# A change to a kernel

A Trainium2 kernel in raw Bass. Each change is traced through the code before it is run; then its result is given, and at the end why.

## The inputs

From the reference program:

~~~python
kernel_name = 'mk_recurrent_d1_jaxref_r8_1aa4d4'
_drawn_inputs = setup_inputs
def setup_inputs(seed: int=0):
    np.random.seed(seed)
    _w = jnp.asarray
    def _L0_attn_setup():
        import jax, jax.numpy as jnp
        import numpy as np
        DIM = 128
        DIM_HEADS = 128
        HEADS = 8
        DHEAD = DIM_HEADS // HEADS
        EPS = 1e-06
        def _l2norm(t, axis=-1):
            n = jnp.sqrt(jnp.sum(t * t, axis=axis, keepdims=True))
            return t / jnp.maximum(n, 1e-12)
        key = jax.random.key(seed)
        k1, k2, k3 = jax.random.split(key, 3)
        x = jax.random.normal(k1, (8, 512, DIM), dtype=jnp.float32)
        norm_weight = jnp.ones((DIM,), dtype=jnp.float32)
        w_qkv = jax.random.normal(k2, (3 * DIM_HEADS, DIM), dtype=jnp.float32) * (1.0 / np.sqrt(DIM))
        temperature = jnp.zeros((HEADS, 1, 1), dtype=jnp.float32)
        w_out = jax.random.normal(k3, (DIM, DIM_HEADS), dtype=jnp.float32) * (1.0 / np.sqrt(DIM_HEADS))
        return {'x': x, 'norm_weight': norm_weight, 'w_qkv': w_qkv, 'temperature': temperature, 'w_out': w_out}
    _L0_attn_in = _L0_attn_setup()
    def _L0_ffn_setup():
        import jax, jax.numpy as jnp
        import numpy as np
        B, S, D, E, F = (2, 256, 128, 8, 512)
        key = jax.random.key(seed)
        ks = jax.random.split(key, 4)
        return {'hidden_states': jax.random.normal(ks[0], (B, S, D), dtype=jnp.float32), 'Wr': jax.random.normal(ks[1], (D, E), dtype=jnp.float32) * (1.0 / np.sqrt(D)), 'W1': jax.random.normal(ks[2], (E, D, F), dtype=jnp.float32) * (1.0 / np.sqrt(D)), 'b1': jnp.zeros((E, F), dtype=jnp.float32), 'W2': jax.random.normal(ks[3], (E, F, D), dtype=jnp.float32) * (1.0 / np.sqrt(F)), 'b2': jnp.zeros((E, D), dtype=jnp.float32)}
    _L0_ffn_in = _L0_ffn_setup()
    _d = {'L0_attn_x': _L0_attn_in['x'], 'L0_attn_norm_weight': _L0_attn_in['norm_weight'], 'L0_attn_w_qkv': _L0_attn_in['w_qkv'], 'L0_attn_temperature': _L0_attn_in['temperature'], 'L0_attn_w_out': _L0_attn_in['w_out'], 'L0_ffn_Wr': _L0_ffn_in['Wr'], 'L0_ffn_W1': _L0_ffn_in['W1'], 'L0_ffn_b1': _L0_ffn_in['b1'], 'L0_ffn_W2': _L0_ffn_in['W2'], 'L0_ffn_b2': _L0_ffn_in['b2']}
    _x0 = _d['L0_attn_x']
    _d['L0_attn_x'] = jax.random.normal(jax.random.fold_in(jax.random.key(seed), 1), (2, 1024, 128), dtype=_x0.dtype)
    del _x0
    return _d
def setup_inputs(seed=0):
    import zlib
    import numpy as np
    out = dict(_drawn_inputs(seed))
    spreads = {'L0_attn_norm_weight': (1.0, 0.6),
     'L0_attn_temperature': (0.0, 2.0),
     'L0_ffn_b1': (0.0, 0.8),
     'L0_ffn_b2': (0.0, 0.8)}
    factors = {}
    for name, (base, spread) in spreads.items():
        noise = np.random.default_rng([zlib.crc32(name.encode()), seed]).standard_normal(out[name].shape)
        drawn = base * np.exp(spread * noise) if base else spread * noise
        out[name] = jnp.asarray(drawn.astype(out[name].dtype))
    for name, factor in factors.items():
        out[name] = (out[name] * factor).astype(out[name].dtype)
    return out
~~~

## The kernel

This version passes the check below. Parts that the changes do not touch are left out, as marked.

~~~python
from contextlib import ExitStack
import concourse.bass as bass
from concourse import mybir
F32 = mybir.dt.float32
BF16 = mybir.dt.bfloat16
I32 = mybir.dt.int32
ALU = mybir.AluOpType
ACT = mybir.ActivationFunctionType
AX_X = mybir.AxisListType.X
At = bass.IndirectOffsetOnAxis
P = 128
NB = 2
NJ = 16
JB = NJ // NB
T = P * NJ
E = 8
F = 512
FC = F // P
# ... lines 19 to 25 stand in the diff
NORM_FLOOR = 1e-12
OUTSIDE = -1e30
NOWHERE = 4 * T
def build(nc, x, norm_w, w_qkv, temperature, w_out, w_r, w1, b1, w2, b2, out):
    x_v = x.rearrange("b (p j) d -> b p j d", p=P)
    out_v = out.rearrange("b n d -> (b n) d")
    rows = nc.dram_tensor("token_rows", (T, ROW), F32).ap()
    rows_v = rows.rearrange("(b p j) r -> b p j r", b=NB, p=P)
    with ExitStack() as ctx:
        def sb(name, shape, dt=F32):
            return ctx.enter_context(nc.sbuf_tensor(name, shape, dt))
        def bank(name):
            return ctx.enter_context(nc.psum_tensor(name, [P, 512], F32))
        def sem(name):
            return ctx.enter_context(nc.semaphore(name))
        ident = sb("ident", [P, P])
        ones = sb("ones", [P, P])
        ones_bf = sb("ones_bf", [P, P], BF16)
        before = sb("before", [P, P], BF16)
        head_gap = sb("head_gap", [P, P])
        head_rows = sb("head_rows", [E, P])
        slot_iota = sb("slot_iota", [P, P], BF16)
        tile_iota = sb("tile_iota", [P, NT])
# ... lines 49 to 67 stand in the diff
        xr = sb("xr", [P, NJ, P])
        xnT = sb("xnT", [P, NJ * P])
        lmax = sb("lmax", [P, NJ])
        is_max = sb("is_max", [P, NJ, E])
        best = sb("best", [P, NJ])
        chosen = sb("chosen", [P, NJ + 1, E], BF16)
# ... lines 74 to 90 stand in the diff
        late = sb("late", [P, NT])
        token1 = sb("token1", [P, NT])
        from_row = sb("from_row", [P, NT], I32)
        to_row = sb("to_row", [P, NT], I32)
        et = sb("et", [1, NT, E - 1])
        ef = sb("ef", [1, NT])
        w_at = sb("w_at", [1, NT], I32)
        b_at = sb("b_at", [1, NT], I32)
        wqkT = sb("wqkT", [P, 2 * P])
        woutT = sb("woutT", [P, P])
        gram = sb("gram", [P, NB, P])
        gw = sb("gw", [P, NB, 2 * P])
        prod = sb("prod", [P, NB, 2 * P])
        n2 = sb("n2", [P, 4])
        nr = sb("nr", [P, 4])
        ni = sb("ni", [P, 4])
        nt_ = sb("nt_", [P, 4])
        etemp = sb("etemp", [P, 1])
        qscale = sb("qscale", [P, NB])
        kdiag = sb("kdiag", [P, NB, P])
        sim = sb("sim", [P, NB, P])
        simq = sb("simq", [P, NB, P])
        smax = sb("smax", [P, NB])
        prob = sb("prob", [P, NB, P])
        psumA = sb("psumA", [P, NB])
        pinv = sb("pinv", [P, NB])
        att = sb("att", [P, NB, P])
        mid = sb("mid", [P, NB, P])
        mat = sb("mat", [P, NB * P])
# ... lines 120 to 126 stand in the diff
        th = [sb(f"th{i}", [P, P]) for i in range(2)]
        qs = sb("qs", [P, P])
        us = sb("us", [P, P])
        banks = [bank(f"bank{i}") for i in range(8)]
        h_ps, hT_ps, xT_ps, y_ps, s_ps = banks[0:2], banks[2:4], banks[4], banks[5], banks[6]
        logits_ps = banks[4][:, 0:NJ * E].rearrange("p (j e) -> p j e", e=E)
        rank_ps = banks[5][:, 0:(NJ + 1) * E].rearrange("p (j e) -> p j e", e=E)
        slots_ps = banks[6][:, 0:2 * NT].rearrange("p (g t) -> p g t", g=2)
        wT_ps = banks[7]
        gram_ps = banks[7][:, 0:NB * P].rearrange("p (b c) -> p b c", b=NB)
        gw_ps = banks[0][:, :].rearrange("p (b c) -> p b c", b=NB)
        sim_ps = banks[1][:, 0:NB * P].rearrange("p (b c) -> p b c", b=NB)
        norm_ps = banks[2][:, 0:4]
        krow_ps = banks[3][:, 0:NB * P].rearrange("p (b c) -> p b c", b=NB)
        temp_ps = banks[2][:, 8:9]
        mid_ps = banks[2][:, 0:NB * P].rearrange("p (b c) -> p b c", b=NB)
        mat_ps = banks[3][:, 0:NB * P].rearrange("p (b c) -> p b c", b=NB)
# ... lines 144 to 157 stand in the diff
        scalars_ready, from_ready, to_ready, tables_ready = (
            sem("scalars_ready"), sem("from_ready"), sem("to_ready"), sem("tables_ready"))
        wT_done, wT_ready, temp_done = sem("wT_done"), sem("wT_ready"), sem("temp_done")
        gram_done, gram_ready, gw_done, gw_ready = sem("gram_done"), sem("gram_ready"), sem("gw_done"), sem("gw_ready")
        prod_ready, norm_done, n2_ready, nroot_ready = sem("prod_ready"), sem("norm_done"), sem("n2_ready"), sem("nroot_ready")
        etemp_ready, kdiag_ready, krow_done = sem("etemp_ready"), sem("kdiag_ready"), sem("krow_done")
        sim_ready, prob_ready, att_ready = sem("sim_ready"), sem("prob_ready"), sem("att_ready")
        mid_done, mid_ready, mat_done, mat_ready = sem("mid_done"), sem("mid_ready"), sem("mat_done"), sem("mat_ready")
        xn_ready, xT_done, xT_ready = sem("xn_ready"), sem("xT_done"), sem("xT_ready")
        h_done, h_ready, hT_done, gelu_ready = sem("h_done"), sem("h_ready"), sem("hT_done"), sem("gelu_ready")
        s_done, s0_ready, s_ready = sem("s_done"), sem("s0_ready"), sem("s_ready")
        y_done, z_ready, tanh_ready = sem("y_done"), sem("z_ready"), sem("tanh_ready")
        q_done, u_done, o_ready = sem("q_done"), sem("u_done"), sem("o_ready")
        def need(eng, semaphore, value):
            if not isinstance(value, int) or value > 0:
                eng.wait_ge(semaphore, value)
        biases = bs[:].rearrange("p e f -> p (e f)")
        def offsets(engine, table, most):
            return nc.values_load_multi_w_load_instructions(
                table[0:1, :], engines=[engine], min_val=0, max_val=most,
                skip_runtime_bounds_check_because="an expert is 0 to 7 by its construction")[1]
        block = ctx.enter_context(nc.Block())
        @block.sync
        def _(sp):
            for b in range(NB):
                sp.dma_start(xe[:, b * JB:(b + 1) * JB, 0:P], x_v[b]).then_inc(x_in[b], 16)
# ... lines 184 to 196 stand in the diff
        @block.gpsimd
        def _(pool):
            steps = [0]
            def link(ins):
                steps[0] += 1
                ins.then_inc(pool_step, 1)
                pool.wait_ge(pool_step, steps[0])
            g = nc.gpsimd
            link(g.memset(ones[:], 1.0))
# ... lines 206 to 212 stand in the diff
            g.iota(slot_iota[:], [[1, P]], base=0, channel_multiplier=0, allow_small_or_imprecise_dtypes=True)
# ... lines 214 to 221 stand in the diff
            link(g.memset(head_gap[:], 0.0))
            gap = head_gap[:].rearrange("p (h i) -> p h i", i=DH)
            link(g.affine_select(out=gap, in_=gap, compare_op=ALU.is_ge, fill=OUTSIDE, base=0,
# ... lines 225 to 238 stand in the diff
            pool.wait_ge(rows_out, 16 * NB)
            pool.wait_ge(from_ready, 1)
            for k in range(NT):
                if k >= 2:
                    pool.wait_ge(row_in[k % 2], 16 * (k // 2))
                g.indirect_dma_start(xg[:, k, :], None, rows, At(ap=from_row[:, k:k + 1], axis=0)
                                     ).then_inc(row_in[k % 2], 16)
            pool.wait_ge(to_ready, 1)
            for k in range(NT):
                pool.wait_ge(o_ready, k + 1)
                g.indirect_dma_start(out_v, At(ap=to_row[:, k:k + 1], axis=0), xg[:, k, 0:P], None,
                                     bounds_check=T - 1, oob_is_err=False).then_inc(result_out, 16)
            pool.wait_ge(result_out, 16 * NT)
        @block.vector
        def _(dve):
            v = nc.vector
            steps = [0]
            def link(ins):
# ... lines 257 to 262 stand in the diff
                    dve.wait_ge(x_in[j // JB], 16)
# ... lines 264 to 272 stand in the diff
            dve.wait_ge(var_ready, 1)
            dve.wait_ge(root_ready, 1)
            link(v.reciprocal(rs[:], rs[:]))
            link(v.tensor_tensor(rt[:], rs[:], rs[:], ALU.mult))
            link(v.tensor_tensor(rt[:], rt[:], v12[:], ALU.mult))
# ... lines 278 to 332 stand in the diff
                                 tile_start[:].unsqueeze(2).to_broadcast([1, NT, E - 1]), ALU.is_le))
            link(v.tensor_reduce(ef[:], et[:], AX_X, ALU.add))
            v.tensor_scalar(w_at[:], ef[:], float(F), None, ALU.mult)
            v.tensor_scalar(b_at[:], ef[:], float(F + P), None, ALU.mult).then_inc(tables_ready, 1)
            link(v.tensor_scalar(late[:], token1[:], 0.0, float(NOWHERE), ALU.is_equal, ALU.mult))
            link(v.tensor_tensor(token1[:], late[:], token1[:], ALU.add))
            v.tensor_scalar(to_row[:], token1[:], -1.0, None, ALU.add).then_inc(to_ready, 1)
            dve.wait_ge(norm_done, 1)
            v.tensor_scalar(n2[:], norm_ps, 0.0, None, ALU.max).then_inc(n2_ready, 1)
            dve.wait_ge(n2_ready, 1)
            dve.wait_ge(nroot_ready, 1)
            link(v.tensor_scalar(nr[:], nr[:], NORM_FLOOR, None, ALU.max))
            link(v.reciprocal(ni[:], nr[:]))
            link(v.tensor_tensor(nt_[:], n2[:], ni[:], ALU.mult))
            link(v.tensor_tensor(nt_[:], nt_[:], nr[:], ALU.add))
            link(v.tensor_scalar(nt_[:], nt_[:], 0.5, NORM_FLOOR, ALU.mult, ALU.max))
            link(v.reciprocal(ni[:], nt_[:]))
            dve.wait_ge(etemp_ready, 1)
            v.tensor_scalar(qscale[:], ni[:, 0:NB], etemp[:, 0:1], None, ALU.mult)
            for b in range(NB):
                last = v.tensor_scalar(kdiag[:, b, :], ident[:], ni[:, NB + b:NB + b + 1], None, ALU.mult)
            last.then_inc(kdiag_ready, 1)
            dve.wait_ge(kdiag_ready, 1)
            for b in range(NB):
                last = v.tensor_scalar(simq[:, b, :], sim_ps[:, b, :], qscale[:, b:b + 1], None, ALU.mult)
            link(last)
            dve.wait_ge(krow_done, 1)
            link(v.tensor_tensor(sim[:], simq[:], krow_ps, ALU.mult))
            link(v.tensor_tensor(sim[:], sim[:], head_gap[:].unsqueeze(1).to_broadcast([P, NB, P]), ALU.add))
            link(v.tensor_reduce(smax[:], sim[:], AX_X, ALU.max))
            v.tensor_scalar(smax[:], smax[:], -1.0, None, ALU.mult).then_inc(sim_ready, 1)
            dve.wait_ge(prob_ready, 1)
            link(v.reciprocal(pinv[:], psumA[:]))
# ... lines 366 to 377 stand in the diff
                v.tensor_tensor(hs[odd][:], h_ps[odd][:], biases[:, bass.ds(b_off[k], F)], ALU.add).then_inc(h_ready, 1)
            def attention(k):
                dve.wait_ge(s0_ready, k + 1)
                row = xg[:, bass.ds(k, 1), :].rearrange("p a r -> p (a r)")
                acc = sg[:, bass.ds(k, 1), :].rearrange("p a r -> p (a r)")
                v.scalar_tensor_tensor(out=acc, in0=s_ps[:, P:2 * P], scalar=row[:, RB:RB + 1], in1=acc,
                                       op0=ALU.mult, op1=ALU.add).then_inc(s_ready, 1)
            def ffn_out(k, odd):
                dve.wait_ge(y_done, k + 1)
                v.tensor_tensor(zs[odd][:], y_ps[:, 0:P], biases[:, bass.ds(b_off[k] + F, P)], ALU.add).then_inc(z_ready, 1)
            def gate(k, odd):
                dve.wait_ge(tanh_ready, k + 1)
                need(dve, u_done, k)
                v.scalar_tensor_tensor(out=qs[:], in0=th[odd][:], scalar=1.0, in1=zs[odd][:],
                                       op0=ALU.add, op1=ALU.mult).then_inc(q_done, 1)
            def times_attention(k):
                acc = sg[:, bass.ds(k, 1), :].rearrange("p a r -> p (a r)")
                dve.wait_ge(q_done, k + 1)
                dve.wait_ge(s_ready, k + 1)
                need(dve, o_ready, k)
                v.tensor_tensor(us[:], qs[:], acc, ALU.mult).then_inc(u_done, 1)
            def add_x(k):
                row = xg[:, bass.ds(k, 1), :].rearrange("p a r -> p (a r)")
                dve.wait_ge(u_done, k + 1)
                v.tensor_tensor(row[:, 0:P], us[:], row[:, 0:P], ALU.add).then_inc(o_ready, 1)
            def turn(i, odd, first=0, last=NT - 1):
                def on(k):
                    return not isinstance(i, int) or 0 <= k < NT
                if on(i + 1):
# ... lines 407 to 446 stand in the diff
            a.activation(nr[:], n2[:], ACT.Sqrt).then_inc(nroot_ready, 1)
            act.wait_ge(sim_ready, 1)
            for b in range(NB):
                last = a.activation(prob[:, b, :], sim[:, b, :], ACT.Exp, bias=smax[:, b:b + 1],
                                    accum_out=psumA[:, b:b + 1])
            last.then_inc(prob_ready, 1)
            act.wait_ge(mid_done, 1)
            a.activation(mid[:], mid_ps, ACT.Copy).then_inc(mid_ready, 1)
# ... lines 455 to 464 stand in the diff
                             scale=xg[:, bass.ds(k, 1), RA:RA + 1].rearrange("p a r -> p (a r)")
                             ).then_inc(s0_ready, 1)
            def gelu(k, odd):
                act.wait_ge(hT_done, k + 1)
                need(act, y_done, k - 1)
                a.activation(gs[odd][:], hT_ps[odd][:], ACT.Gelu).then_inc(gelu_ready, 1)
            def tanh(k, odd):
                act.wait_ge(z_ready, k + 1)
                need(act, q_done, k - 1)
                a.activation(th[odd][:], zs[odd][:], ACT.Tanh,
                             scale=xg[:, bass.ds(k, 1), HALF_P:HALF_P + 1].rearrange("p a r -> p (a r)")
                             ).then_inc(tanh_ready, 1)
            def turn(i, odd):
# ... lines 478 to 527 stand in the diff
            last.then_inc(gw_done, 1)
            pe.wait_ge(tags_ready, 1)
            for j in range(NJ):
                pe.wait_ge(in_slot_ready, j + 1)
                last = t.matmul(slots_ps, in_slot[:, j, :], tagged[:, j, :, :], start=(j == 0), stop=(j == NJ - 1))
            last.then_inc(slots_done, 1)
            pe.wait_ge(gw_ready, 1)
# ... lines 535 to 541 stand in the diff
                                    ones[:, 0:1], start=True, stop=True)
            last.then_inc(norm_done, 1)
            pe.wait_ge(kdiag_ready, 1)
            for b in range(NB):
                last = t.matmul(krow_ps[:, b, :], ones[:], kdiag[:, b, :], start=True, stop=True)
            last.then_inc(krow_done, 1)
            pe.wait_ge(att_ready, 1)
            for b in range(NB):
                last = t.matmul(mid_ps[:, b, :], att[:, b, :], woutT[:], start=True, stop=True)
            last.then_inc(mid_done, 1)
            pe.wait_ge(mid_ready, 1)
            for b in range(NB):
                last = t.matmul(mat_ps[:, b, :], wqkv[:, 2, :], mid[:, b, :], start=True, stop=True)
            last.then_inc(mat_done, 1)
            def transpose_x(k, odd):
                pe.wait_ge(xn_ready, k + 1)
                need(pe, xT_ready, k)
                t.transpose(xT_ps[:, 0:P], xns[odd][:], ident[:]).then_inc(xT_done, 1)
# ... lines 560 to 570 stand in the diff
                for c in range(FC):
                    last = t.transpose(hT_ps[odd][:, c * P:(c + 1) * P], hs[odd][:, c * P:(c + 1) * P], ident[:])
                last.then_inc(hT_done, 1)
            def product2(k, odd):
                pe.wait_ge(gelu_ready, k + 1)
                need(pe, z_ready, k)
                for c in range(FC):
                    last = t.matmul(y_ps[:, 0:P], gs[odd][:, c * P:(c + 1) * P], w2s[:, bass.ds(w_off[k] + c * P, P)],
                                    start=(c == 0), stop=(c == FC - 1))
                last.then_inc(y_done, 1)
            def turn(i, odd):
                def on(k):
                    return not isinstance(i, int) or 0 <= k < NT
                if on(i + 2):
# ... lines 585 to 600 stand in the diff
        'L0_ffn_Wr', 'L0_ffn_W1', 'L0_ffn_b1', 'L0_ffn_W2', 'L0_ffn_b2']
_OUTS = [((2, 1024, 128), 'float32')]
def kernel(**inputs):
    import numpy as _np
    import concourse.bacc as _bacc
    from concourse import mybir as _mybir
    from concourse.bass_utils import run_bass_kernel_spmd as _run
    nc = _bacc.Bacc("TRN2", target_bir_lowering=False, num_devices=1)
    arrays, args = {}, []
    for name in _INS:
        a = _np.ascontiguousarray(inputs[name])
        arrays[f"in_{name}_dram"] = a
        args.append(nc.dram_tensor(f"in_{name}_dram", a.shape, _mybir.dt.from_np(a.dtype), kind="ExternalInput").ap())
    for i, (shape, dtype) in enumerate(_OUTS):
        dt = _mybir.dt.from_np(_np.dtype(dtype))
        args.append(nc.dram_tensor(f"out_{i}_dram", shape, dt, kind="ExternalOutput").ap())
# ... lines 617 to 620 left out
~~~

## The check

Each version is built for the chip and then run in the instruction-level simulator with its race detector on. The run must end, and the outputs must be finite and agree with the reference within bounds. A version can fail by a data race, a semaphore race, a deadlock, NaN or inf, wrong values, a read of memory that it has not written, or a refusal by the build. The simulator fills memory that was never written with NaN and refuses most reads of bytes that still belong to an earlier tile.

## Change 1, to the kernel above

~~~diff
--- before.py
+++ after.py
@@ -19,7 +19,7 @@
 NT = T // P + E - 1
 DH = 16
 SHIFT = 7
-MEAN, RSTD, RA, RB, HALF_P = P, P + 1, P + 2, P + 3, P + 4
+SHIFTED, RSTD, RA, RB, HALF_P = P, P + 1, P + 2, P + 3, P + 4
 ROW = P + 8
 LN_EPS = 1e-5
 RMS_EPS = 1e-6
@@ -49,19 +49,23 @@
         tile_start = sb("tile_start", [1, NT])
         rev_e = sb("rev_e", [P, E])
         earlier_e = sb("earlier_e", [P, E, E])
-        id_p = sb("id_p", [P, 1])
+        id_p = sb("id_p", [P, NB])
         id_j = sb("id_j", [P, NJ])
+        expert_row = sb("expert_row", [E, E, P])
         xe = sb("xe", [P, NJ, ROW])
         wqkv = sb("wqkv", [P, 3, P])
         wout = sb("wout", [P, P])
         nw = sb("nw", [P, 1])
         temp = sb("temp", [E, 1])
         wr = sb("wr", [P, E])
+        be = sb("be", [E, F + P])
         w1s = sb("w1s", [P, E * F])
         w2s = sb("w2s", [P, E * F])
         bs = sb("bs", [P, E, F + P])
         stats = sb("stats", [P, NJ, 6])
+        mv = sb("mv", [P, NJ, 2])
         v12 = sb("v12", [P, 2, NJ])
+        shift = sb("shift", [P, 2, NJ])
         rs = sb("rs", [P, 2, NJ])
         rt = sb("rt", [P, 2, NJ])
         xn = sb("xn", [P, NJ, P])
@@ -74,17 +78,14 @@
         below = sb("below", [P, NJ, E])
         expo = sb("expo", [P, NJ, E])
         psum_e = sb("psum_e", [P, NJ])
-        half_p = sb("half_p", [P, NJ])
+        p_max = sb("p_max", [P, NJ])
         rfac = sb("rfac", [P, NJ])
         tiles_i = sb("tiles_i", [P, 2, E], I32)
-        tiles_f = sb("tiles_f", [P, E])
         ee = sb("ee", [P, E, E])
         base = sb("base", [P, E])
         place = sb("place", [P, NJ, E])
-        pos = sb("pos", [P, NJ])
         pos_i = sb("pos_i", [P, NJ], I32)
         ab_i = sb("ab_i", [P, 2, NJ], I32)
-        ab = sb("ab", [P, 2, NJ])
         in_tile = sb("in_tile", [P, NJ, NT], BF16)
         tagged = sb("tagged", [P, NJ, 2, NT], BF16)
         in_slot = sb("in_slot", [P, NJ, P], BF16)
@@ -120,7 +121,7 @@
         xg = sb("xg", [P, NT, ROW])
         sg = sb("sg", [P, NT, P])
         xns = [sb(f"xns{i}", [P, P]) for i in range(2)]
-        xTs = [sb(f"xTs{i}", [P, P]) for i in range(2)]
+        xTs = [sb(f"xTs{i}", [P, P]) for i in range(4)]
         hs = [sb(f"hs{i}", [P, F]) for i in range(2)]
         gs = [sb(f"gs{i}", [P, F]) for i in range(2)]
         zs = [sb(f"zs{i}", [P, P]) for i in range(2)]
@@ -144,14 +145,16 @@
         x_in = [sem(f"x_in{b}") for b in range(NB)]
         att_w_in = sem("att_w_in")
         wr_in = sem("wr_in")
-        w1_in, w2_in, b1_in, b2_in = sem("w1_in"), sem("w2_in"), sem("b1_in"), sem("b2_in")
+        w1_in, w2_in, b_in = sem("w1_in"), sem("w2_in"), sem("b_in")
+        bias_ps, bias2_ps, bias_kept = sem("bias_ps"), sem("bias2_ps"), sem("bias_kept")
         rows_out = sem("rows_out")
         row_in = [sem(f"row_in{i}") for i in range(2)]
         result_out = sem("result_out")
         pool_step, dve_step = sem("pool_step"), sem("dve_step")
         const_ready = sem("const_ready")
         var_ready, root_ready, rs_ready = sem("var_ready"), sem("root_ready"), sem("rs_ready")
-        xn_tok, xr_tok, xT_tok_ps, xT_tok = sem("xn_tok"), sem("xr_tok"), sem("xT_tok_ps"), sem("xT_tok")
+        xT_tok_ps, shift_ready, warm = sem("xT_tok_ps"), sem("shift_ready"), sem("warm")
+        xn_tok, xr_tok, xT_tok = ([sem(f"{n}{i}") for i in range(2)] for n in ("xn_tok", "xr_tok", "xT_tok"))
         logits_done, below_ready, expo_ready = sem("logits_done"), sem("below_ready"), sem("expo_ready")
         chosen_ready, rank_done, tags_ready = sem("chosen_ready"), sem("rank_done"), sem("tags_ready")
         in_slot_ready, slots_done = sem("in_slot_ready"), sem("slots_done")
@@ -184,13 +187,9 @@
             sp.dma_start(wr[:], w_r).then_inc(wr_in, 16)
             sp.dma_start(wqkv[:], w_qkv.rearrange("(s o) c -> o s c", s=3)).then_inc(att_w_in, 16)
             sp.dma_start(wout[:], w_out).then_inc(att_w_in, 16)
-            sp.dma_start(nw[:], norm_w.rearrange("(c a) -> c a", a=1)).then_inc(att_w_in, 16)
-            sp.dma_start(temp[:], temperature.rearrange("h a b -> h (a b)")).then_inc(att_w_in, 16)
             sp.dma_start(w1s[:].rearrange("d (e f) -> d e f", e=E), w1.rearrange("e d f -> d e f")).then_inc(w1_in, 16)
-            sp.dma_start(bs[:, :, 0:F], b1.partition_broadcast(P)).then_inc(b1_in, 16)
             sp.dma_start(w2s[:].rearrange("f (e c d) -> f e c d", e=E, c=FC),
                          w2.rearrange("e (c f) d -> f e c d", c=FC)).then_inc(w2_in, 16)
-            sp.dma_start(bs[:, :, F:F + P], b2.partition_broadcast(P)).then_inc(b2_in, 16)
             sp.wait_ge(scalars_ready, 1)
             for b in range(NB):
                 sp.dma_start(rows_v[b], xe[:, b * JB:(b + 1) * JB, :]).then_inc(rows_out, 16)
@@ -206,7 +205,7 @@
             link(g.affine_select(out=ident[:], in_=ones[:], compare_op=ALU.is_equal, fill=0.0, base=0,
                                  pattern=[[-1, P]], channel_multiplier=1))
             g.memset(ones_bf[:], 1.0)
-            g.memset(xe[:, :, MEAN:ROW], 0.0)
+            g.memset(xe[:, :, SHIFTED:ROW], 0.0)
             g.memset(chosen[:, NJ:NJ + 1, :], 0.0)
             g.affine_select(out=before[:], in_=ones[:], compare_op=ALU.is_gt, fill=0.0, base=0,
                             pattern=[[1, P]], channel_multiplier=-1)
@@ -214,8 +213,8 @@
             g.iota(tile_iota[:], [[1, NT]], base=0, channel_multiplier=0, allow_small_or_imprecise_dtypes=True)
             g.iota(tile_start[:], [[P, NT]], base=0, channel_multiplier=0, allow_small_or_imprecise_dtypes=True)
             g.iota(rev_e[:], [[-1, E]], base=E, channel_multiplier=0, allow_small_or_imprecise_dtypes=True)
-            g.iota(id_p[:], [[0, 1]], base=0, channel_multiplier=JB, allow_small_or_imprecise_dtypes=True)
-            g.iota(id_j[:], [[P, NB], [1, JB]], base=1, channel_multiplier=0, allow_small_or_imprecise_dtypes=True)
+            g.iota(id_p[:], [[T // NB, NB]], base=0, channel_multiplier=JB, allow_small_or_imprecise_dtypes=True)
+            g.iota(id_j[:], [[0, NB], [1, JB]], base=1, channel_multiplier=0, allow_small_or_imprecise_dtypes=True)
             link(g.memset(earlier_e[:], float(P)))
             g.affine_select(out=earlier_e[:], in_=earlier_e[:], compare_op=ALU.is_gt, fill=0.0, base=0,
                             pattern=[[1, E], [-1, E]], channel_multiplier=0)
@@ -225,14 +224,18 @@
                                  pattern=[[-DH, E], [0, DH]], channel_multiplier=1))
             link(g.affine_select(out=gap, in_=gap, compare_op=ALU.is_ge, fill=OUTSIDE, base=DH - 1,
                                  pattern=[[DH, E], [0, DH]], channel_multiplier=-1))
+            link(g.affine_select(out=expert_row[:], in_=ones[0:E, :].unsqueeze(1).to_broadcast([E, E, P]),
+                                 compare_op=ALU.is_equal, fill=0.0, base=0, pattern=[[-1, E], [0, P]],
+                                 channel_multiplier=1))
             hr = head_rows[:].rearrange("p (h i) -> p h i", i=DH)
             g.affine_select(out=hr, in_=ones[0:E, :].rearrange("p (h i) -> p h i", i=DH), compare_op=ALU.is_equal,
                             fill=0.0, base=0, pattern=[[-1, E], [0, DH]], channel_multiplier=1
                             ).then_inc(const_ready, 1)
             pool.wait_ge(rs_ready, 1)
-            for j in range(NJ):
-                g.tensor_scalar(xr[:, j, :], xe[:, j, 0:P], xe[:, j, MEAN:MEAN + 1], rs[:, 1, j:j + 1],
-                                ALU.subtract, ALU.mult).then_inc(xr_tok, 1)
+            pool.wait_ge(shift_ready, 1)
+            for j in range(0, NJ, 2):
+                g.tensor_scalar(xr[:, j, :], xe[:, j, 0:P], rs[:, 1, j:j + 1], shift[:, 1, j:j + 1],
+                                ALU.mult, ALU.add).then_inc(xr_tok[0], 1)
             for b in range(NB):
                 pool.wait_ge(gw_ready, 1)
                 g.tensor_tensor(prod[:, b, :], gw[:, b, :], wqkT[:], ALU.mult).then_inc(prod_ready, 1)
@@ -257,6 +260,7 @@
                 steps[0] += 1
                 ins.then_inc(dve_step, 1)
                 dve.wait_ge(dve_step, steps[0])
+            v.memset(v12[:, 0, 0:1], 1.0).then_inc(warm, 1)
             dve.wait_ge(const_ready, 1)
             for j in range(NJ):
                 if j % JB == 0:
@@ -264,9 +268,9 @@
                 last = v.bn_stats(stats[:, j, :], xe[:, j, 0:P])
             link(last)
             for j in range(NJ):
-                last = v.bn_aggr(xe[:, j, MEAN:MEAN + 2], stats[:, j, :])
+                last = v.bn_aggr(mv[:, j, :], stats[:, j, :])
             link(last)
-            var = xe[:, :, MEAN + 1]
+            var = mv[:, :, 1]
             v.tensor_scalar(v12[:, 0, :], var, LN_EPS, None, ALU.add)
             v.tensor_scalar(v12[:, 1, :], var, 1.0 + RMS_EPS, RMS_EPS * LN_EPS, ALU.mult, ALU.add
                             ).then_inc(var_ready, 1)
@@ -278,55 +282,62 @@
             link(v.tensor_scalar(rt[:], rt[:], -0.5, 1.5, ALU.mult, ALU.add))
             v.tensor_tensor(rs[:], rs[:], rt[:], ALU.mult).then_inc(rs_ready, 1)
             dve.wait_ge(rs_ready, 1)
+            v.scalar_tensor_tensor(out=shift[:], in0=mv[:, :, 0].unsqueeze(1).to_broadcast([P, 2, NJ]), scalar=-1.0,
+                                   in1=rs[:], op0=ALU.mult, op1=ALU.mult).then_inc(shift_ready, 1)
+            for j in range(0, NJ, 2):
+                v.tensor_scalar(xn[:, j, :], xe[:, j, 0:P], mv[:, j, 0:1], rs[:, 0, j:j + 1],
+                                ALU.subtract, ALU.mult).then_inc(xn_tok[0], 1)
+            dve.wait_ge(shift_ready, 1)
+            v.tensor_copy(xe[:, :, SHIFTED], shift[:, 0, :])
             v.tensor_copy(xe[:, :, RSTD], rs[:, 0, :])
-            for j in range(NJ):
-                v.tensor_scalar(xn[:, j, :], xe[:, j, 0:P], xe[:, j, MEAN:MEAN + 1], rs[:, 0, j:j + 1],
-                                ALU.subtract, ALU.mult).then_inc(xn_tok, 1)
             link(v.tensor_tensor(rfac[:], rs[:, 0, :], v12[:, 0, :], ALU.mult))
             link(v.tensor_tensor(rfac[:], rfac[:], rs[:, 1, :], ALU.mult))
+            for g4 in range(1, 4, 2):
+                dve.wait_ge(xT_tok_ps, g4 + 1)
+                v.tensor_copy(xnT[:, g4 * F:(g4 + 1) * F], banks[g4][:]).then_inc(xT_tok[1], 1)
             dve.wait_ge(logits_done, 1)
             link(v.tensor_reduce(lmax[:], logits_ps, AX_X, ALU.max))
             link(v.tensor_tensor(is_max[:], logits_ps, lmax[:].unsqueeze(2).to_broadcast([P, NJ, E]), ALU.is_equal))
-            v.tensor_tensor(below[:], logits_ps, lmax[:].unsqueeze(2).to_broadcast([P, NJ, E]), ALU.subtract
-                            ).then_inc(below_ready, 1)
             rev = rev_e[:].unsqueeze(1).to_broadcast([P, NJ, E])
             link(v.tensor_tensor(is_max[:], is_max[:], rev, ALU.mult))
             link(v.tensor_reduce(best[:], is_max[:], AX_X, ALU.max))
             v.tensor_tensor(chosen[:, 0:NJ, :], rev, best[:].unsqueeze(2).to_broadcast([P, NJ, E]), ALU.is_equal
                             ).then_inc(chosen_ready, 1)
+            v.tensor_tensor(below[:], logits_ps, lmax[:].unsqueeze(2).to_broadcast([P, NJ, E]), ALU.subtract
+                            ).then_inc(below_ready, 1)
             dve.wait_ge(expo_ready, 1)
             link(v.tensor_reduce(psum_e[:], expo[:], AX_X, ALU.add))
-            link(v.tensor_scalar(psum_e[:], psum_e[:], 2.0, None, ALU.mult))
-            link(v.reciprocal(half_p[:], psum_e[:]))
-            v.tensor_copy(xe[:, :, HALF_P], half_p[:])
-            v.tensor_tensor(xe[:, 0:JB, RA], rfac[:, 0:JB], half_p[:, 0:JB], ALU.mult)
-            v.tensor_tensor(xe[:, JB:NJ, RB], rfac[:, JB:NJ], half_p[:, JB:NJ], ALU.mult
-                            ).then_inc(scalars_ready, 1)
+            link(v.reciprocal(p_max[:], psum_e[:]))
+            v.tensor_scalar(xe[:, :, HALF_P], p_max[:], 0.5, None, ALU.mult)
+            for b, at in enumerate((RA, RB)):
+                half = slice(b * JB, (b + 1) * JB)
+                last = v.scalar_tensor_tensor(out=xe[:, half, at], in0=p_max[:, half], scalar=0.5, in1=rfac[:, half],
+                                              op0=ALU.mult, op1=ALU.mult)
+            last.then_inc(scalars_ready, 1)
             dve.wait_ge(rank_done, 1)
             dve.wait_ge(chosen_ready, 1)
             link(v.tensor_scalar(tiles_i[:, 0, :], rank_ps[:, NJ, :], float(P - 1), None, ALU.add))
             link(v.tensor_scalar(tiles_i[:, 1, :], tiles_i[:, 0, :], SHIFT, None, ALU.arith_shift_right))
-            link(v.tensor_copy(tiles_f[:], tiles_i[:, 1, :]))
-            link(v.tensor_tensor(ee[:], earlier_e[:], tiles_f[:].unsqueeze(1).to_broadcast([P, E, E]), ALU.mult))
+            link(v.tensor_tensor(ee[:], earlier_e[:], tiles_i[:, 1, :].unsqueeze(1).to_broadcast([P, E, E]), ALU.mult))
             link(v.tensor_reduce(base[:], ee[:], AX_X, ALU.add))
             link(v.tensor_tensor(place[:], rank_ps[:, 0:NJ, :], base[:].unsqueeze(1).to_broadcast([P, NJ, E]), ALU.add))
             link(v.tensor_tensor(place[:], place[:], chosen[:, 0:NJ, :], ALU.mult))
-            link(v.tensor_reduce(pos[:], place[:], AX_X, ALU.add))
-            link(v.tensor_copy(pos_i[:], pos[:]))
+            with nc.allow_low_precision(reason="sums of whole numbers below 2**24, and int32 holds them"):
+                link(v.tensor_reduce(pos_i[:], place[:], AX_X, ALU.add))
             v.tensor_scalar(ab_i[:, 0, :], pos_i[:], SHIFT, None, ALU.arith_shift_right)
             link(v.tensor_scalar(ab_i[:, 1, :], pos_i[:], P - 1, None, ALU.bitwise_and))
-            link(v.tensor_copy(ab[:], ab_i[:]))
-            link(v.tensor_tensor(in_tile[:], ab[:, 0, :].unsqueeze(2).to_broadcast([P, NJ, NT]),
+            link(v.tensor_tensor(in_tile[:], ab_i[:, 0, :].unsqueeze(2).to_broadcast([P, NJ, NT]),
                                  tile_iota[:].unsqueeze(1).to_broadcast([P, NJ, NT]), ALU.is_equal))
-            v.tensor_scalar(tagged[:, :, 0, :], in_tile[:], id_p[:, 0:1], None, ALU.mult)
+            for b in range(NB):
+                half = slice(b * JB, (b + 1) * JB)
+                v.tensor_scalar(tagged[:, half, 0, :], in_tile[:, half, :], id_p[:, b:b + 1], None, ALU.mult)
             v.tensor_tensor(tagged[:, :, 1, :], in_tile[:], id_j[:].unsqueeze(2).to_broadcast([P, NJ, NT]), ALU.mult
                             ).then_inc(tags_ready, 1)
             for j in range(NJ):
-                v.tensor_scalar(in_slot[:, j, :], slot_iota[:], ab[:, 1, j:j + 1], None, ALU.is_equal
+                v.tensor_scalar(in_slot[:, j, :], slot_iota[:], ab_i[:, 1, j:j + 1], None, ALU.is_equal
                                 ).then_inc(in_slot_ready, 1)
             dve.wait_ge(slots_done, 1)
-            link(v.tensor_scalar(late[:], slots_ps[:, 1, :], float(P), float(T // NB - P), ALU.is_ge, ALU.mult))
-            link(v.tensor_tensor(late[:], late[:], slots_ps[:, 1, :], ALU.add))
+            link(v.tensor_copy(late[:], slots_ps[:, 1, :]))
             link(v.tensor_tensor(token1[:], late[:], slots_ps[:, 0, :], ALU.add))
             v.tensor_scalar(from_row[:], token1[:], -1.0, 0.0, ALU.add, ALU.max).then_inc(from_ready, 1)
             link(v.tensor_tensor(et[:], base[0:1, 1:E].unsqueeze(1).to_broadcast([1, NT, E - 1]),
@@ -366,12 +377,6 @@
             for b in range(NB):
                 last = v.tensor_scalar(att[:, b, :], prob[:, b, :], pinv[:, b:b + 1], None, ALU.mult)
             last.then_inc(att_ready, 1)
-            def normalise(k, odd):
-                dve.wait_ge(row_in[odd], 8 * (k + 1) if odd else 8 * k + 16)
-                need(dve, xT_done, k - 1)
-                row = xg[:, bass.ds(k, 1), :].rearrange("p a r -> p (a r)")
-                v.tensor_scalar(xns[odd][:], row[:, 0:P], row[:, MEAN:MEAN + 1], row[:, RSTD:RSTD + 1],
-                                ALU.subtract, ALU.mult).then_inc(xn_ready, 1)
             def hidden(k, odd):
                 dve.wait_ge(h_done, k + 1)
                 need(dve, hT_done, k - 1)
@@ -407,40 +412,62 @@
                     hidden(i + 1, 1 - odd)
                 if on(i - 2):
                     gate(i - 2, odd)
-                if on(i + 1):
-                    attention(i + 1)
-                if on(i + 3):
-                    normalise(i + 3, 1 - odd)
                 if on(i - 2):
                     times_attention(i - 2)
                 if on(i - 1):
-                    ffn_out(i - 1, 1 - odd)
+                    attention(i - 1)
                 if on(i - 2):
                     add_x(i - 2)
-            dve.wait_ge(b1_in, 16)
-            dve.wait_ge(b2_in, 16)
+                if on(i - 1):
+                    ffn_out(i - 1, 1 - odd)
+            dve.wait_ge(bias_kept, E + 2)
             dve.wait_ge(tables_ready, 1)
             b_off = offsets(mybir.EngineType.DVE, b_at, (E - 1) * (F + P))
             for i in range(-4, NT + 2):
                 turn(i, i % 2)
         @block.scalar
         def _(act):
+            def keep_bias(e):
+                act.wait_ge(bias_ps, e + 1)
+                nc.scalar.activation(bs[:, e, 0:F], banks[5 + e % 2][:], ACT.Copy).then_inc(bias_kept, 1)
             a = nc.scalar
+            act.dma_start(be[:, 0:F], b1).then_inc(b_in, 16)
+            act.dma_start(be[:, F:F + P], b2).then_inc(b_in, 16)
+            act.dma_start(nw[:], norm_w.rearrange("(c a) -> c a", a=1)).then_inc(att_w_in, 16)
+            act.dma_start(temp[:], temperature.rearrange("h a b -> h (a b)")).then_inc(att_w_in, 16)
+            act.wait_ge(warm, 1)
+            a.activation(rt[:, 0, 0:1], v12[:, 0, 0:1], ACT.Sqrt)
+            for e in range(4):
+                keep_bias(e)
             act.wait_ge(wT_done, 1)
             act.wait_ge(att_w_in, 64)
             a.activation(wqkT[:], wT_ps[:, 0:2 * P], ACT.Copy, scale=nw[:, 0:1])
             a.activation(woutT[:], wT_ps[:, 2 * P:3 * P], ACT.Copy).then_inc(wT_ready, 1)
             act.wait_ge(var_ready, 1)
             a.activation(rs[:], v12[:], ACT.Sqrt).then_inc(root_ready, 1)
-            for g4 in range(4):
+            act.wait_ge(rs_ready, 1)
+            act.wait_ge(shift_ready, 1)
+            for j in range(1, NJ, 2):
+                a.activation(xn[:, j, :], xe[:, j, 0:P], ACT.Identity, bias=shift[:, 0, j:j + 1],
+                             scale=rs[:, 0, j:j + 1]).then_inc(xn_tok[1], 1)
+            for g4 in range(0, 4, 2):
                 act.wait_ge(xT_tok_ps, g4 + 1)
-                a.activation(xnT[:, g4 * F:(g4 + 1) * F], banks[g4][:], ACT.Copy).then_inc(xT_tok, 1)
+                a.activation(xnT[:, g4 * F:(g4 + 1) * F], banks[g4][:], ACT.Copy).then_inc(xT_tok[0], 1)
+            for e in range(4, E):
+                keep_bias(e)
+            for j in range(1, NJ, 2):
+                a.activation(xr[:, j, :], xe[:, j, 0:P], ACT.Identity, bias=shift[:, 1, j:j + 1],
+                             scale=rs[:, 1, j:j + 1]).then_inc(xr_tok[1], 1)
             act.wait_ge(below_ready, 1)
             a.activation(expo[:], below[:], ACT.Exp).then_inc(expo_ready, 1)
             act.wait_ge(temp_done, 1)
             a.activation(etemp[:], temp_ps, ACT.Exp).then_inc(etemp_ready, 1)
             act.wait_ge(gram_done, NB)
             a.activation(gram[:], gram_ps, ACT.Copy).then_inc(gram_ready, 1)
+            for h in range(2):
+                act.wait_ge(bias2_ps, h + 1)
+                a.activation(bs[:, h * 4:(h + 1) * 4, F:F + P], banks[2 + h][:].rearrange("p (e d) -> p e d", e=4), ACT.Copy
+                             ).then_inc(bias_kept, 1)
             act.wait_ge(gw_done, 1)
             a.activation(gw[:], gw_ps, ACT.Copy).then_inc(gw_ready, 1)
             act.wait_ge(n2_ready, 1)
@@ -455,10 +482,15 @@
             act.wait_ge(mat_done, 1)
             a.activation(mat[:].rearrange("p (b c) -> p b c", b=NB), mat_ps, ACT.Copy, scale=nw[:, 0:1]
                          ).then_inc(mat_ready, 1)
-            def keep_xT(k, odd):
+            def normalise(k, odd):
+                act.wait_ge(row_in[odd], 16 * (k // 2 + 1))
+                need(act, xT_done, k - 1)
+                a.activation(xns[odd][:], xg[:, k, 0:P], ACT.Identity, bias=xg[:, k, SHIFTED:SHIFTED + 1],
+                             scale=xg[:, k, RSTD:RSTD + 1]).then_inc(xn_ready, 1)
+            def keep_xT(k):
                 act.wait_ge(xT_done, k + 1)
-                need(act, s_done, k - 1)
-                a.activation(xTs[odd][:], xT_ps[:, 0:P], ACT.Copy).then_inc(xT_ready, 1)
+                need(act, s_done, k - 3)
+                a.activation(xTs[k % 4][:], xT_ps[:, 0:P], ACT.Copy).then_inc(xT_ready, 1)
             def attention(k):
                 act.wait_ge(s_done, k + 1)
                 a.activation(sg[:, bass.ds(k, 1), :].rearrange("p a r -> p (a r)"), s_ps[:, 0:P], ACT.Copy,
@@ -478,50 +510,67 @@
                 def on(k):
                     return not isinstance(i, int) or 0 <= k < NT
                 if on(i + 2):
-                    keep_xT(i + 2, odd)
-                if on(i + 1):
-                    attention(i + 1)
+                    keep_xT(i + 2)
+                if on(i + 3):
+                    normalise(i + 3, 1 - odd)
                 if on(i):
                     gelu(i, odd)
                 if on(i - 1):
+                    attention(i - 1)
                     tanh(i - 1, 1 - odd)
-            for i in range(-2, NT + 1):
+            for i in range(-3, NT + 1):
                 turn(i, i % 2)
         @block.tensor
         def _(pe):
             t = nc.tensor
+            def spread_bias(e):
+                need(pe, bias_kept, e - 1)
+                t.matmul(banks[5 + e % 2][:], expert_row[:, e, :], be[:, 0:F], start=True, stop=True
+                         ).then_inc(bias_ps, 1)
             pe.wait_ge(const_ready, 1)
+            pe.wait_ge(b_in, 32)
+            for e in range(5):
+                spread_bias(e)
             pe.wait_ge(att_w_in, 64)
             t.transpose(wT_ps[:, 0:P], wqkv[:, 0, :], ident[:])
             t.transpose(wT_ps[:, P:2 * P], wqkv[:, 1, :], ident[:])
             t.transpose(wT_ps[:, 2 * P:3 * P], wout[:], ident[:]).then_inc(wT_done, 1)
             for j in range(NJ):
-                pe.wait_ge(xn_tok, j + 1)
+                pe.wait_ge(xn_tok[j % 2], j // 2 + 1)
                 last = t.transpose(banks[j // 4][:, (j % 4) * P:(j % 4 + 1) * P], xn[:, j, :], ident[:])
                 if j % 4 == 3:
                     last.then_inc(xT_tok_ps, 1)
             pe.wait_ge(wr_in, 16)
             for j in range(NJ):
                 if j % 4 == 0:
-                    pe.wait_ge(xT_tok, j // 4 + 1)
+                    pe.wait_ge(xT_tok[j // 4 % 2], j // 8 + 1)
                 last = t.matmul(logits_ps[:, j, :], xnT[:, j * P:(j + 1) * P], wr[:], start=True, stop=True)
             last.then_inc(logits_done, 1)
             t.matmul(temp_ps, head_rows[:], temp[:], start=True, stop=True).then_inc(temp_done, 1)
+            for e in range(5, E):
+                spread_bias(e)
             def grams(b):
                 for j in range(b * JB, (b + 1) * JB):
-                    pe.wait_ge(xr_tok, j + 1)
+                    pe.wait_ge(xr_tok[j % 2], j % NJ // 2 + 1)
                     last = t.matmul(gram_ps[:, b, :], xr[:, j, :], xr[:, j, :],
                                     start=(j == b * JB), stop=(j == (b + 1) * JB - 1))
                 last.then_inc(gram_done, 1)
-            pe.wait_ge(wT_ready, 1)
-            grams(0)
             pe.wait_ge(chosen_ready, 1)
+            pe.wait_ge(bias_kept, E)
             t.matmul(rank_ps, before[:], chosen[:], start=True, stop=False, skip_group_check=True)
             for c in range(1, NJ + 1):
                 last = t.matmul(rank_ps[:, c:, :], ones_bf[:], chosen[:, 0:NJ + 1 - c, :], start=False,
                                 stop=(c == NJ), skip_group_check=True)
             last.then_inc(rank_done, 1)
+            pe.wait_ge(wT_ready, 1)
+            grams(0)
             grams(1)
+            pe.wait_ge(etemp_ready, 1)
+            for e in range(E):
+                last = t.matmul(banks[2 + e // 4][:, e % 4 * P:(e % 4 + 1) * P], expert_row[:, e, :], be[:, F:F + P],
+                                start=True, stop=True)
+                if e % 4 == 3:
+                    last.then_inc(bias2_ps, 1)
             pe.wait_ge(gram_ready, 1)
             for b in range(NB):
                 last = t.matmul(gw_ps[:, b, :], gram[:, b, :], wqkT[:], start=True, stop=True)
@@ -535,7 +584,7 @@
             for b in range(NB):
                 t.matmul(sim_ps[:, b, :], wqkT[:, 0:P], gw[:, b, P:2 * P], start=True, stop=True)
             pe.wait_ge(prod_ready, NB)
-            pe.wait_ge(etemp_ready, 1)
+            pe.wait_ge(bias_kept, E + 2)
             for b in range(NB):
                 for s in range(2):
                     last = t.matmul(norm_ps[:, s * NB + b:s * NB + b + 1], prod[:, b, s * P:(s + 1) * P],
@@ -560,11 +609,11 @@
             def product1(k, odd):
                 pe.wait_ge(xT_ready, k + 1)
                 need(pe, h_ready, k - 1)
-                t.matmul(h_ps[odd][:], xTs[odd][:], w1s[:, bass.ds(w_off[k], F)], start=True, stop=True
+                t.matmul(h_ps[odd][:], xTs[k % 4][:], w1s[:, bass.ds(w_off[k], F)], start=True, stop=True
                          ).then_inc(h_done, 1)
-            def attention(k, odd):
+            def attention(k):
                 need(pe, s_ready, k)
-                t.matmul(s_ps[:, 0:NB * P], xTs[odd][:], mat[:], start=True, stop=True).then_inc(s_done, 1)
+                t.matmul(s_ps[:, 0:NB * P], xTs[k % 4][:], mat[:], start=True, stop=True).then_inc(s_done, 1)
             def transpose_h(k, odd):
                 pe.wait_ge(h_ready, k + 1)
                 need(pe, gelu_ready, k - 1)
@@ -585,16 +634,17 @@
                     transpose_x(i + 2, odd)
                 if on(i + 1):
                     product1(i + 1, 1 - odd)
-                    attention(i + 1, 1 - odd)
                 if on(i):
                     transpose_h(i, odd)
                 if on(i - 1):
+                    if i == 1:
+                        pe.wait_ge(mat_ready, 1)
+                    attention(i - 1)
                     product2(i - 1, 1 - odd)
             pe.wait_ge(tables_ready, 1)
             w_off = offsets(mybir.EngineType.PE, w_at, (E - 1) * F)
             pe.wait_ge(w1_in, 16)
             pe.wait_ge(w2_in, 16)
-            pe.wait_ge(mat_ready, 1)
             for i in range(-2, NT + 1):
                 turn(i, i % 2)
 _INS = ['L0_attn_x', 'L0_attn_norm_weight', 'L0_attn_w_qkv', 'L0_attn_temperature', 'L0_attn_w_out',
~~~

### Trace

1. The hunks in order.
- `MEAN` becomes `SHIFTED`; new `expert_row` [8,8,128], `be` [8,640], `mv`, `shift`, `p_max`; `id_p` is [P,2]; `tiles_f`, `pos`, `ab` go; `xTs` has four buffers.
- Semaphores: `b_in`, `bias_ps`, `bias2_ps`, `bias_kept`, `shift_ready`, `warm`; `xn_tok`, `xr_tok`, `xT_tok` become pairs.
- Sync drops the `nw`, `temp`, `b1`, `b2` loads; ScalarE issues them.
- GpSimd: new iotas, `expert_row`, `xr` for even j.
- VectorE: `warm` memset, `mv`, `shift`, even `xn`, copies of banks 1 and 3, `below` moved, int32 routing operands, `late` a plain copy, `normalise` removed.
- ScalarE: `keep_bias` from banks 5 and 6, odd `xn` and `xr`, `bias2` from banks 2 and 3, `normalise`, `keep_xT` mod 4.
- TensorE: `spread_bias`, rank before grams, `bias2` matmuls, `attention` moved to i-1.

2. Warm-up. VectorE writes `v12[:, 0, 0:1]` with `warm`; ScalarE waits and runs `activation(rt[:, 0, 0:1], v12[:, 0, 0:1], ACT.Sqrt)` with no increment. VectorE later rewrites the same bytes: `v.tensor_scalar(v12[:, 0, :], var, LN_EPS, None, ALU.add)`. Does anything order ScalarE's read before that write? The printed VectorE waits in between are `const_ready` (GpSimd), `x_in[0]` and `x_in[1]` (sync DMAs) and its own `dve_step`. GpSimd waits on nothing from ScalarE before `const_ready`, and sync issues the x loads first. No path leads from the warm Sqrt to VectorE before `var_ready`. The read and the rewrite of `v12[:, 0, 0]` are unordered on every schedule: a write-after-read race in SBUF. ScalarE also has four DMA issues in front of the Sqrt, so its time is not tied to VectorE's. The write to `rt` is safe: VectorE writes `rt` after `root_ready`, raised by a later ScalarE Sqrt, and the Trainium skill, in "PSUM — Partial Sum Buffer", calls the ScalarE queue strict FIFO.

3. Bias banks. `spread_bias(e)` writes bank 5+e%2 after `bias_kept >= e-1`. e=0,1 do not wait; e=2 (bank 5) needs 1, the copy of e=0; e=4 needs 3; e=7 (bank 6) needs 6, copies 0..5. Each reuse follows its reader. Is there a cycle? ScalarE keeps 0..3 and then waits `wT_done`; TensorE spreads 0..4, needing at most 3, and then raises `wT_done`. ScalarE's `keep_bias(5)` waits for `bias_ps >= 6`, issued after the logits, which need `xT_tok[0]` = 2 (ScalarE, earlier in its order) and `xT_tok[1]` = 2 (VectorE, needing only `xT_tok_ps`). No cycle forms. `rank_ps` in bank 5 waits `bias_kept >= E` = 8, and `slots_ps` in bank 6 comes later still.

4. Load counts. `att_w_in`: two sync DMAs and two ScalarE DMAs, 64 in all, and both waits are for 64. `b_in`: two DMAs, one wait for 32. Only full totals are waited on, so no partial count can pass.

5. `expert_row` is 1 where partition minus e equals 0, so `expert_row[:, e, :]` [8,128] times `be[:, 0:F]` [8,512] copies row e of b1 to 128 partitions, one bank wide. It is linked before the instruction that raises `const_ready`, and TensorE waits on that.

6. Split `xn`. TensorE waits `xn_tok[j % 2] >= j // 2 + 1`: j=0 gives [0]>=1, j=7 gives [1]>=4, j=15 gives [1]>=8; each has one producer with eight increments. ScalarE computes x·rs + shift with shift = -mean·rs after `rs_ready` and `shift_ready`, the same value as (x-mean)·rs. The logits wait: j=0 [0]>=1 (bank 0), j=4 [1]>=1 (bank 1), j=8 [0]>=2, j=12 [1]>=2. ScalarE reads banks 0 and 2, VectorE banks 1 and 3, so the banks differ. `xr_tok` runs the same numbers: j=15 gives [1]>=8.

7. Banks 2 and 3. `temp_ps` is written after the logits' wait on `xT_tok[0]` = 2, which covers the bank 2 copy. The `bias2` matmuls follow `etemp_ready` and `xT_tok[1]` = 2. ScalarE reads bank 2 after `bias2_ps >= 1` while TensorE writes bank 3. `norm_ps` waits `bias_kept >= 10`, and `krow_ps` follows it in program order. All closed by those waits.

8. Token ids. `id_p[p,b]` = 1024b + 8p; the largest, 2040 = 8·255, has eight significant bits and fits bf16 in `tagged`. `id_j` is 1..8 for each half. The sum is 1024b + 8p + jj + 1, the row of `rows_v` plus one, and an empty slot gives 0. The old `late` correction is no longer needed. `HALF_P` = 0.5/sum and RA, RB = 0.5·p_max·rfac equal the old values; the other halves stay zero from the GpSimd memset, which precedes `const_ready` and now starts at the same column 128.

9. New operands. `ab_i[:, 1, j:j + 1]` is an int32 pointer scalar; the Trainium skill's page "DVE: scalar operands, raw-bit mode, write accounting and state across instructions" lists int32 pointer scalars as converted on load, exact below 2^24. `tiles_i` and `ab_i` as int32 tensor inputs hold small numbers. The add-reduce into int32 `pos_i` carries `allow_low_precision`. Whether the builder accepts an int32 scalar with `is_equal` against bf16 data the Trainium skill does not say; this stays open. No VectorE instruction takes two PSUM inputs, and GpSimd touches no PSUM.

10. Main loop, NT = 23. `normalise(k)` waits `row_in[odd] >= 16*(k//2+1)`: k=0 16, k=3 32, k=22 192 = 12 even gathers; GpSimd waits before each reuse. `xns` reuse needs `xT_done >= k-1`. `keep_xT(k)` needs `s_done >= k-3`, the attention of k-4 on the same buffer, and `product1(k-4)` precedes it on TensorE. Liveness: TensorE turn i needs `xn_ready` i+3 (ScalarE turn i-1), `xT_ready` i+2 (ScalarE turn i-1), `s_ready` i-1 (VectorE turn i-1). VectorE `attention(i-1)` needs ScalarE `attention(i-1)` in turn i, which needs TensorE turn i; that needs `h_ready` i+1 and `z_ready` i-1, both from VectorE turn i-1. No cycle. `mat_ready` is waited at i=1, before `attention(0)`. `s_ps` is rewritten after `s_ready`, which follows `s0_ready`. `add_x(k)` overwrites `xg` long after `normalise(k)` through the chain to `u_done`.

11. Space: the growth is about 4 KiB + 2.5 KiB + 1 KiB per partition, small beside w1s, w2s and bs at 52 KiB.

12. Weighing. The counts, banks, values and loop close. The warm Sqrt's read of `v12[:, 0, 0:1]` has no edge to VectorE's rewrite on any schedule, and it comes early in the run; the result is discarded, so only the race detector would object. A build refusal of the int32 operands would come first but no printed line shows it. The forecast is a data race on `v12`.

Verdict before the run: it fails with a data race (chance of passing: 17 in 100).

### Result

The version failed with a data race.

~~~text
RaceCondition: Single-core race (core 0)
WRITE(v12) without proper synchronization with prior op READ(v12) which is Activation instruction #5, but this WRITE is only synchronized with Activation instructions through #0.
Prior Instruction I-1131 : ACT Activation wait:S[warm]>=1 out=[dt.float32@rt_set:[[32, 128], [1, 1]]] in=[dt.float32@v12_set:[[32, 128], [1, 1]], 0, 1, 0] func=ActivationFunctionType.Sqrt 
Current Instruction I-334 : DVE TensorScalarPtr wait:S[dve_step]>=2 out=[dt.float32@v12_set:[[32, 128], [1, 16]]] in=[dt.float32@mv_set+1:[[32, 128], [2, 16]], 0.00001] op0=AluOpType.add reverse0=False op1=AluOpType.bypass reverse1=False apply_transpose=False is_tensor_scalar_addr=False is_scalar_tensor_tensor=False is_tensor_tensor_scan=False negate_second_output=False 
~~~

## Trying a fix

Step 2 found this fault: the READ(v12) is ScalarE's `warm` Sqrt, I-1131, and the WRITE(v12) is VectorE's `LN_EPS` add, I-334. A repair must keep warm data off early-rewritten bytes; `rt` serves, because `root_ready` already orders its rewrite.

~~~diff
--- before.py
+++ after.py
@@ -261,5 +261,5 @@
                 ins.then_inc(dve_step, 1)
                 dve.wait_ge(dve_step, steps[0])
-            v.memset(v12[:, 0, 0:1], 1.0).then_inc(warm, 1)
+            v.memset(rt[:, 0, 0:1], 1.0).then_inc(warm, 1)
             dve.wait_ge(const_ready, 1)
             for j in range(NJ):
@@ -437,5 +437,5 @@
             act.dma_start(temp[:], temperature.rearrange("h a b -> h (a b)")).then_inc(att_w_in, 16)
             act.wait_ge(warm, 1)
-            a.activation(rt[:, 0, 0:1], v12[:, 0, 0:1], ACT.Sqrt)
+            a.activation(rt[:, 0, 0:1], rt[:, 0, 0:1], ACT.Sqrt)
             for e in range(4):
                 keep_bias(e)
~~~

The memset and Sqrt meet through `warm`. VectorE next writes `rt` after `root_ready`, raised by a ScalarE Sqrt later in that engine's order, so the read and write are both covered. `v12` has only its real writer left. No count or space changes. The remaining risk is a fault hidden behind this early stop, in the int32 routing operands or the loop; the loop's bank reuse recounts clean, including bank 3 behind `xn_ready`. Chance of passing: 85 in 100.

The patched version passed the check.

The run confirms that moving the warm data to `rt` removes the race, and the check found no second fault behind it; the patched version was not run on a chip. The patch cures the fault: no early-rewritten byte is read by the warm Sqrt. It adds no wait and gives up no overlap and no part of the change. A small buffer of its own for the warm-up would serve as well. The try's "must" is too strict: the warm data could also stay in `v12` if the warm Sqrt raised a semaphore that VectorE waited on before the `LN_EPS` add, at the price of one more wait.

## Why change 1 failed

The deciding rule comes from the message: a write must be synchronized with an earlier read on another engine, and a wait in front of the read orders only what came before it. In the earlier kernel VectorE had the same write, but ScalarE's printed read of that buffer came after `var_ready`, which VectorE raises after the write.

By the code only the checker objects: whichever value is read, `v.tensor_tensor(rt[:], rs[:], rs[:], ALU.mult)` overwrites the result after `root_ready`, unread. A chip run: not run.

The trace in hindsight. Step 2 decided it and holds. The trace named no second fault, and none showed.

Step 9's open doubt is settled: the failing version was built and ran, and the patched version keeps the int32 operands, so the builder accepts them and the outputs agree within the check's bounds. Step 2's closing of the write to `rt[:, 0, 0:1]` is borne out too: the patched version keeps that output and passes.

To carry over. When a change adds a read on one engine, even in a throwaway warm-up instruction, check who next writes those bytes and whether a semaphore leads to that writer from the read or from a later compute instruction in the same engine's order; the wait in front of the read orders only the earlier write.
